# A change to a kernel

A Trainium2 kernel in Tile. Each change is traced through the code before it is run; then its result is given, and at the end why.

## The inputs

From the reference program:

~~~python
kernel_name = 'mk_conv_seq_d4_conv_nchw96_9845b7'
~~~

The reference program's inputs, by name, type and shape:

~~~text
x: float32 [64, 96, 28, 28]
L0_conv_r_w1: float32 [24, 96]
L0_conv_r_b1: float32 [24]
L0_conv_r_w2: float32 [4, 24]
L0_conv_r_b2: float32 [4]
L0_conv_exp_w: float32 [576, 96]
L0_conv_bn1_g: float32 [576]
L0_conv_bn1_b: float32 [576]
L0_conv_bn1_m: float32 [576]
L0_conv_bn1_v: float32 [576]
L0_conv_dw_w: float32 [4, 576, 5, 5]
L0_conv_bn2_g: float32 [576]
L0_conv_bn2_b: float32 [576]
L0_conv_bn2_m: float32 [576]
L0_conv_bn2_v: float32 [576]
L0_conv_se_w1: float32 [24, 576]
L0_conv_se_b1: float32 [24]
L0_conv_se_w2: float32 [576, 24]
L0_conv_se_b2: float32 [576]
L0_conv_pw_w: float32 [4, 96, 576]
L0_conv_bn3_g: float32 [96]
L0_conv_bn3_b: float32 [96]
L0_conv_bn3_m: float32 [96]
L0_conv_bn3_v: float32 [96]
L1_conv_w1: float32 [576, 96, 1, 1]
L1_conv_g1: float32 [576]
L1_conv_b1: float32 [576]
L1_conv_m1: float32 [576]
L1_conv_v1: float32 [576]
L1_conv_wd: float32 [576, 1, 3, 3]
L1_conv_g2: float32 [576]
L1_conv_b2: float32 [576]
L1_conv_m2: float32 [576]
L1_conv_v2: float32 [576]
L1_conv_w3: float32 [96, 576, 1, 1]
L1_conv_g3: float32 [96]
L1_conv_b3: float32 [96]
L1_conv_m3: float32 [96]
L1_conv_v3: float32 [96]
L2_conv_ln_g: float32 [96]
L2_conv_ln_b: float32 [96]
L2_conv_p1_w: float32 [96, 96]
L2_conv_p1_b: float32 [96]
L2_conv_p2_in_w: float32 [96, 96]
L2_conv_p2_in_b: float32 [96]
L2_conv_p2_dw_w: float32 [96, 1, 3, 3]
L2_conv_p2_dw_b: float32 [96]
L2_conv_A_log: float32 [96, 16]
L2_conv_Dp: float32 [96]
L2_conv_x_proj_w: float32 [38, 96]
L2_conv_dt_proj_w: float32 [96, 6]
L2_conv_dt_proj_b: float32 [96]
L2_conv_n2_g: float32 [96]
L2_conv_n2_b: float32 [96]
L2_conv_ca_w1: float32 [12, 96]
L2_conv_ca_b1: float32 [12]
L2_conv_ca_w2: float32 [96, 12]
L2_conv_ca_b2: float32 [96]
L3_conv_w1: float32 [576, 96, 1, 1]
L3_conv_g1: float32 [576]
L3_conv_b1: float32 [576]
L3_conv_m1: float32 [576]
L3_conv_v1: float32 [576]
L3_conv_wd: float32 [576, 1, 3, 3]
L3_conv_g2: float32 [576]
L3_conv_b2: float32 [576]
L3_conv_m2: float32 [576]
L3_conv_v2: float32 [576]
L3_conv_w3: float32 [96, 576, 1, 1]
L3_conv_g3: float32 [96]
L3_conv_b3: float32 [96]
L3_conv_m3: float32 [96]
L3_conv_v3: float32 [96]
~~~

## The kernel

This version passes the check below. Parts that the changes do not touch are left out, as marked.

~~~python
from contextlib import ExitStack
import numpy as np
import concourse.bass as bass
import concourse.tile as tile
from concourse import mybir
from concourse._compat import with_exitstack
F32 = mybir.dt.float32
AF = mybir.ActivationFunctionType
ALU = mybir.AluOpType
AX = mybir.AxisListType
PSUM = bass.MemoryType.PSUM
P = 128
C = 96
HID = 576
HW = 784
HALF = 392
NT = 5
E = 4
RH = 24
NS = 16
R = 6
MID = 12
SEQ = 196
LSEQ = 197
J = 3
NQ = 4
LP = 2 * LSEQ
NG = 9
# ... lines 29 to 31 left out
        self.parts, self.at, self.n = [], {}, 0
    def add(self, name, a):
        a = np.asarray(a, dtype=np.float32)
        self.at[name] = (self.n, a.shape)
# ... lines 36 to 39 left out
        at = 0
# ... lines 41 to 54 left out
    for k, key in zip("gbmv", (g, b, m, v)):
# ... lines 56 to 92 left out
    dw = np.zeros((96 + RH, E, 360), np.float32)
# ... lines 94 to 103 left out
    p.add("se_b2", _groups(q["se_b2"], 16))
# ... lines 105 to 117 left out
    p.add("dw", _taps(q["wd"].reshape(HID, 3, 3), 32).reshape(P, 18 * 6))
# ... lines 119 to 148 left out
PE, ACT, DVE, POOL, SP = "PE", "ACT", "DVE", "POOL", "SP"
EXP, LN, SILU = "exp", "ln", "silu"
# ... lines 151 to 157 left out
class Buf:
    def __init__(self, pool):
        self.pool, self.ap, self.users, self.left, self.end = pool, None, 0, 0, 0.0
    def __call__(self):
        return self.ap
class Op:
# ... lines 164 to 171 stand in the diff
    GRACE = {PE: 0.3, ACT: 0.2, DVE: 0.25, POOL: 0.25, SP: 0.0}
    def __init__(self, kernel):
        self.k = kernel
        self.ops = []
        self.writer, self.readers, self.latest = {}, {}, {}
        self.due = 0.0
    def buf(self, pool):
        return Buf(pool)
    def op(self, engine, cost, fn, r=(), w=(), due=None, table=None, nbytes=0, after=()):
        o = Op()
        o.engine, o.cost, o.fn, o.table, o.nbytes = engine, cost, fn, table, nbytes
        o.due = self.due if due is None else due
        o.n = len(self.ops)
        o.bufs = [b for b in (*r, *w) if isinstance(b, Buf)]
        o.allocs = []
        deps, order = set(), set()
        for key in r:
            if key in self.writer:
                deps.add(self.writer[key])
        for key in w:
            if key in self.writer:
                deps.add(self.writer[key])
            elif isinstance(key, Buf):
                o.allocs.append(key)
                if key.pool not in self.ANY_ORDER:
                    order.add(self.latest.get(key.pool, o))
                    self.latest[key.pool] = o
            deps.update(self.readers.get(key, ()))
        for key in after:
            order.update(self.readers.get(key, ()))
        for key in r:
            self.readers.setdefault(key, set()).add(o)
        for key in w:
            self.writer[key] = o
            self.readers[key] = set()
        deps.discard(o)
        order -= deps | {o}
        o.out, o.wait, o.ready = [], len(deps) + len(order), 0.0
        for d in deps:
            d.out.append((o, True))
        for d in order:
            d.out.append((o, False))
# ... lines 214 to 224 stand in the diff
        last = {}
        def place(o):
# ... lines 227 to 236 left out
        while left:
            best = None
            for e, q in queue.items():
# ... lines 240 to 253 left out
                key = lambda c: (c[1].due + (8.0 if c[1].table and c[1].table != table else 0.0), c[1].n)
# ... lines 255 to 263 left out
            if o.table and o.table != table:
                cost += self.TABLE
                table = o.table
            free[e] = end = t + cost
            if o.nbytes:
                dma = max(dma, t + 0.5) + o.nbytes / self.RATE
                end = dma + self.LAND
            o.end = end
            for b in o.allocs:
                s = slots[b.pool]
                i = min((i for i in range(len(s)) if s[i] is None or not s[i].left), key=lambda i: s[i].end if s[i] else 0.0)
                s[i] = b
# ... lines 276 to 286 stand in the diff
        self.span = max(free.values())
        self.free = free
    def emit(self, o, last):
# ... lines 290 to 305 left out
GRACE_KEYS = (PE, ACT, DVE, POOL, SP)
class Consts:
    def __init__(self, tile_, at):
        self.tile, self.at = tile_, at
    def __call__(self, name):
        off, shape = self.at[name]
        n = int(np.prod(shape[1:]))
        ap = self.tile[: shape[0], off : off + n]
        if len(shape) == 3:
            ap = ap.rearrange("p (a b) -> p a b", a=shape[1])
        elif len(shape) == 4:
# ... lines 317 to 326 stand in the diff
        B=(2, [P, 2, LP]),
        C=(2, [P, 2, LP]),
        dl=(3, [P, 2, LP]),
        du=(3, [P, 2, LP]),
        tmp=(2, [C, HALF]),
        dt=(1, [64 + R, HALF]),
        gs=(3, [C, 40]),
        expert=(2, [P, NG, C]),
# ... lines 335 to 343 stand in the diff
        b=(1, [P, 1024]),
    )
# ... lines 346 to 367 stand in the diff
        self.pools = {name: psum if name in ("ps", "y", "b") else work for name in self.POOLS}
        self.plan = None
    def take(self, pool, i):
        return self.pools[pool].tile(self.POOLS[pool][1], F32, tag=f"{pool}{i}", name=pool)
    def tile(self, shape, name):
        return self.cpool.tile(shape, F32, name=name)
# ... lines 374 to 378 left out
    def bn(self, c, name, eps, key):
# ... lines 380 to 382 left out
        scale = self.tile(shape, f"{key}_{name}s")
        bias = self.tile(shape, f"{key}_{name}b")
# ... lines 385 to 389 left out
    def fold_bn3(self, c, w3, eps):
        nc = self.nc
        inv, tmp = self.inv
# ... lines 393 to 396 left out
    def spread_taps(self, out, taps, mask):
        k, n = taps.shape
        cb = mask.shape[1]
        self.nc.gpsimd.tensor_tensor(
            out,
            taps.rearrange("k (n a) -> k n a", a=1).to_broadcast([k, n, cb]),
            mask.rearrange("k (a c) -> k a c", a=1).to_broadcast([k, n, cb]),
            ALU.mult,
        )
# ... lines 406 to 411 stand in the diff
            self.inv = tuple(fold.tile([P, C], F32, name=f"inv{i}", bufs=1) for i in range(2))
            self.bn1_0 = self.bn(c0, "bn1", 1e-3, "l0")
            self.bn2_0 = self.bn(c0, "bn2", 1e-3, "l0")
            _, self.b3_0 = self.bn(c0, "bn3", 1e-3, "l0")
            for e in range(E):
                t = fold.tile([P, NG, C], F32, name="expert")
# ... lines 418 to 421 left out
            for layer, c in ((1, c1), (3, c3)):
                k = f"l{layer}"
                bn1 = self.bn(c, "bn1", 1e-5, k)
                bn2 = self.bn(c, "bn2", 1e-5, k)
# ... lines 426 to 431 stand in the diff
        nc.scalar.activation(self.A, c2("A"), AF.Exp)
        nc.vector.tensor_scalar(self.A, self.A, -1.0, None, ALU.mult)
        self.D4 = self.tile([C, 1], "D4")
        nc.vector.tensor_scalar(self.D4, c2("Dp"), 4.0, None, ALU.mult)
        self.ncb2 = self.tile([C, 1], "ncb2")
        nc.vector.tensor_scalar(self.ncb2, c2("ca_b2"), -1.0, None, ALU.mult)
        self.hn = self.tile([C + 1, 2, 16, 16], "hn")
# ... lines 439 to 444 left out
        self.au = [(self.tile([C, 2, SEQ], f"a{i}"), self.tile([C, 2, SEQ], f"u{i}")) for i in range(2)]
# ... lines 446 to 453 left out
            nc.gpsimd.memset(t, 0.0)
        self.ex = [self.dpool.tile([HID, 2, 16, 32], F32, name=f"ex{i}") for i in range(3)]
# ... lines 456 to 469 stand in the diff
        nc, pl, x, ex = self.nc, self.plan, d["x"], d["ex"]
        w1 = d["c"]("w1")
        scale, bias = d["bn1"]
        def evict(dst, ps, t):
            dst = dst[:, ::-1] if d["k"] == 3 else dst
            nc.scalar.activation(
# ... lines 476 to 478 left out
                bias=bias[:, t : t + 1],
                scale=scale[:, t : t + 1],
# ... lines 481 to 503 left out
        ps, pad = pl.buf("ps"), self.hpad
# ... lines 505 to 519 left out
        pl.op(PE, 0.68, mm, r=d["keys"], w=[ps], after=["hpad"])
        pl.op(ACT, 0.68, lambda: evict(pad[:, :, :, 2:30], ps, 4), r=[ps], w=["hpad"], table=d["table"])
        pl.op(ACT, 0.7, store, r=["hpad"], w=[("ex", d["exkey"], 4)], nbytes=230000)
        yield
    def rows(self, d, rep, ch, n):
        nc, k, cb = self.nc, d["k"], d["cb"]
        src = d["ex"][ch : ch + n * cb].rearrange("(b c) o r w -> c b o (r w)", b=n)
        for i in range(k + 1):
            slot, row = i % 2, (i + (k == 3)) // 2
# ... lines 529 to 532 left out
    def load(self, d, u):
        nc, pl, k, cb, layer = self.nc, self.plan, d["k"], d["cb"], d["layer"]
# ... lines 535 to 538 left out
        rep, wd = pl.buf("rep"), pl.buf("wd")
        pl.op(
            SP, 0.4 * (k + 1), lambda: self.rows(d, rep, ch, n),
            r=[("ex", d["exkey"], ch // P)], w=[rep], nbytes=(k + 1) * cb * n * 1792,
        )
# ... lines 544 to 552 stand in the diff
        rep, wd = d["units"][u]
        scale, bias = d["bn2"]
        off = k // 2
        def conv(ps, lo, b, dx, o):
            w = wd()[: (k + 1) * cb].rearrange("k (n c) -> k n c", c=cb)
# ... lines 558 to 566 left out
        def evict(ps, at, acc, sums=None):
            d["accs"].append(acc)
            def f():
                kw = dict(accum_out=sums()[:, at : at + 1]) if sums else {}
                nc.scalar.activation(
                    acc(), ps()[:, :HALF], d["func"], bias=bias[:, at : at + 1], scale=scale[:, at : at + 1], **kw
                )
# ... lines 574 to 607 left out
    def project(self, d):
        nc, pl, accs = self.nc, self.plan, d["accs"]
        if d["layer"] == 0:
            wp = self.squeeze_excite(d)
            terms = lambda o: [(wp()[:, o, g], accs[g]()) for g in range(NG)]
        else:
            wp = "none"
# ... lines 615 to 618 left out
        for o in range(2):
            ps = pl.buf("ps")
            def mm(o=o, ps=ps):
                ts = terms(o)
                for i, (w, a) in enumerate(ts):
                    nc.tensor.matmul(ps()[:C, :HALF], w, a, start=(i == 0), stop=(i == len(ts) - 1))
            def add(o=o, ps=ps):
                xs = d["x"].rearrange("c (r o w) -> c o r w", o=2, w=28)[:, o]
                nc.vector.scalar_tensor_tensor(
                    xs, ps()[:C, :HALF].rearrange("c (r w) -> c r w", w=28), d["b3"], xs, ALU.add, ALU.add
                )
# ... lines 630 to 644 stand in the diff
        pl.op(
            PE, 0.2, lambda: nc.tensor.matmul(ps()[:RH, :1], c("r_w1"), rw()[:C, 9:10], start=True, stop=True),
# ... lines 647 to 680 stand in the diff
                    ps()[96 : 96 + RH, :1], c("se_w1")[:, g], sums()[:, g : g + 1], start=(g == 0), stop=(g == NG - 1)
                )
        pl.op(PE, 1.2, squeeze, r=[sums], w=[ps])
        pl.op(
            ACT, 0.26,
            lambda: nc.scalar.activation(
                z(), ps()[96 : 96 + RH, :1], AF.Silu, bias=c("se_b1")[96:], scale=1.0 / HW
            ),
            r=[ps], w=[sc], table=SILU,
        )
        def excite():
# ... lines 692 to 739 stand in the diff
            nxt = jobs[i + 1][0] if i + 1 < len(jobs) else ahead
            gen = None
            at = lambda f: start + length * f
            done = 0
            for u in range(units):
                pl.due = at(u / units) - 14.0
                self.load(d, u)
                pl.due = at(u / units)
                self.depthwise(d, u)
                if u == (1 if units == 5 else 2) and nxt:
                    gen = self.expand(nxt)
                    if nxt["layer"] == 0:
                        self.routing(nxt)
                if gen:
                    want = 5 * (u + 1) // units if u + 1 < units else 5
                    while done < want:
                        pl.due = at((u + 0.5) / units) - 3.0
                        next(gen)
                        done += 1
            start += length
            pl.due = start
# ... lines 761 to 772 stand in the diff
                nc.vector.bn_stats(st, imgs[i])
# ... lines 774 to 816 stand in the diff
                nc.tensor.matmul(
                    ps()[:C, :HALF],
                    c("dw")[:, k],
                    self.hn[:, :, k // 3 : k // 3 + 14, k % 3 : k % 3 + 14],
# ... lines 821 to 823 left out
        pl.op(PE, 6.0, taps, r=["hn"], w=[ps])
# ... lines 825 to 828 left out
        ps = pl.buf("ps")
        pl.op(
            PE, 0.68, lambda ps=ps: nc.tensor.matmul(ps()[:C, :HALF], c("p1"), inside[:C], start=True, stop=True),
# ... lines 832 to 834 left out
            ACT, 0.6, lambda ps=ps: nc.scalar.activation(flat(a), ps()[:C, :HALF], AF.Silu, bias=c("p1_b")),
            r=[ps], w=[q["akey"]], table=SILU,
        )
        ps, dt = pl.buf("ps"), pl.buf("dt")
# ... lines 839 to 842 left out
        pl.op(DVE, 0.56, lambda ps=ps: nc.vector.tensor_copy(dt()[64:], ps()[64 : 64 + R, :HALF]), r=[ps], w=[dt])
        cols = lambda t: t.rearrange("c q (w r) -> c q w r", w=14)
        def bc(ps=ps):
# ... lines 846 to 850 left out
        ps2 = pl.buf("ps")
        pl.op(
            PE, 0.68, lambda: nc.tensor.matmul(ps2()[:C, :HALF], c("wde")[64:], dt()[64:], start=True, stop=True),
            r=[dt], w=[ps2],
# ... lines 855 to 879 stand in the diff
        pl.op(
            ACT, 0.35, lambda: nc.scalar.dma_start(self.ddd[i2], self.dd.rearrange("c k i l -> c (k i l)")),
            r=["dd0", "dd1", "dd2", "dd3"], w=[("ddd", i2)], nbytes=605184,
        )
    def spread(self, pool, key, due, src):
        nc, pl = self.nc, self.plan
        t = pl.buf(pool)
        pl.op(SP, 0.4, lambda: nc.sync.dma_start(t(), src), r=[key], w=[t], nbytes=403456, due=due)
        return t
    def scans(self, q, at):
        nc, pl, c, i2 = self.nc, self.plan, self.c[2], q["i"]
# ... lines 891 to 894 left out
        def channels(k, j):
            v = self.ddd[i2][32 * j : 32 * j + 32, 2 * k * LP : 2 * (k + 1) * LP]
            return v.rearrange("c (a o l) -> c a o l", a=1, o=2).to_broadcast([32, 4, 2, LP])
        def collect(nq, hs):
            def f():
# ... lines 900 to 907 stand in the diff
                            v,
# ... lines 909 to 915 stand in the diff
            B = self.spread("B", ("bcd", i2), at(i) - 14.0, states(0, nq))
            if nq == 0:
                for j in range(J):
                    dl[j] = self.spread("dl", ("ddd", i2), at(j) - 14.0, channels(0, j))
                    du[j] = self.spread("du", ("ddd", i2), at(j) - 14.0, channels(1, j))
            Cs = self.spread("C", ("bcd", i2), at(i) - 10.0, states(32, nq))
            hs = []
            for j in range(J):
# ... lines 924 to 928 left out
                def decay(f=f, d=dl[j], a=self.A[:, i + j : i + j + 1]):
                    nc.scalar.activation(
                        f[:, :, :, :SEQ],
                        d().rearrange("p o (i l) -> p o i l", i=2)[:, :, :, :SEQ],
                        AF.Exp,
                        scale=a,
                    )
                pl.op(ACT, 0.95, decay, r=[dl[j]], w=[("decay", n)], table=EXP, due=pl.due - 5.0)
# ... lines 937 to 968 stand in the diff
    def tail(self, q):
        nc, pl, c, a, u = self.nc, self.plan, self.c[2], q["a"], q["u"]
        flat = lambda t: t.rearrange("c q l -> c (q l)")
        pl.op(
            DVE, 0.65,
# ... lines 974 to 1046 stand in the diff
@with_exitstack
# ... lines 1048 to 1068 stand in the diff
    from concourse.bass_utils import run_bass_kernel_spmd as _run
    nc = _bacc.Bacc("TRN2", target_bir_lowering=False, num_devices=1)
    packs = [pack_l0(inputs), pack_l1(inputs, 1), pack_l2(inputs), pack_l1(inputs, 3)]
    arrays = {"x_dram": np.ascontiguousarray(inputs["x"])}
    for i, p in enumerate(packs):
# ... lines 1074 to 1084 left out
~~~

## The check

Each version is built for the chip and then run in the instruction-level simulator with its race detector on. The run must end, and the outputs must be finite and agree with the reference within bounds. A version can fail by a data race, a semaphore race, a deadlock, NaN or inf, wrong values, a read of memory that it has not written, or a refusal by the build. The simulator fills memory that was never written with NaN and refuses most reads of bytes that still belong to an earlier tile. Tile gives a tile its slot at its first write; tiles of one tag take their slots in the order in which the code first writes them, while other ready work may be reordered; a deadlock over slots is found when the kernel is built.

## Change 1, to the kernel above

~~~diff
--- before.py
+++ after.py
@@ -164,8 +164,8 @@
     pass
 class Plan:
     AHEAD = 45.0
-    HOP = 0.12
-    LAND = 2.2
+    HOP = {PE: 1.0, DVE: 0.6, ACT: 0.4, POOL: 0.4, SP: 0.2}
+    LAND = 2.5
     RATE = 300e3
     TABLE = 1.28
     ANY_ORDER = ("ps", "gs")
@@ -214,11 +214,11 @@
         for b in set(o.bufs):
             b.left += 1
         self.ops.append(o)
-    def run(self):
-        free = dict.fromkeys(GRACE_KEYS, 0.0)
+    def run(self, start=0.0):
+        free = dict.fromkeys(GRACE_KEYS, start)
         slots = {name: [None] * n for name, n in self.k.slots.items()}
         queue = {e: [] for e in free}
-        table, dma, now, left = None, 0.0, 0.0, len(self.ops)
+        table, dma, left = None, start, len(self.ops)
         for o in self.ops:
             if not o.wait:
                 queue[o.engine].append(o)
@@ -276,11 +276,11 @@
                 b.ap = self.k.take(b.pool, i)
             for b in set(o.bufs):
                 b.left -= 1
-                b.end = max(b.end, end + self.HOP)
+                b.end = max(b.end, end + 0.2)
             for d, data in o.out:
                 d.wait -= 1
                 if data:
-                    d.ready = max(d.ready, end + (self.HOP if d.engine != e or o.nbytes else 0.0))
+                    d.ready = max(d.ready, end + (self.HOP[d.engine] if d.engine != e or o.nbytes else 0.0))
                 if not d.wait:
                     queue[d.engine].append(d)
             self.emit(o, last)
@@ -317,10 +317,10 @@
             ap = ap.rearrange("p (a b c) -> p a b c", a=shape[1], b=shape[2])
         return ap
 class Kernel:
-    T = 290.0
+    T = 165.0
     POOLS = dict(
         rep=(3, [P, 4, 14, 32]),
-        wd=(2, [P, 768]),
+        wd=(3, [P, 768]),
         acc=(12, [P, HALF]),
         h=(6, [P, 2, LP]),
         g=(2, [P, 2, LP]),
@@ -335,9 +335,9 @@
         wp=(1, [P, 2, NG, C]),
         kern=(2, [96, NG * 40]),
         rw=(3, [P, 16]),
-        hdb=(1, [RH, P + 1]),
+        hdb=(1, [RH, P]),
         sums=(3, [P, NG]),
-        sc=(2, [P, 3 * NG + 1]),
+        sc=(2, [P, 2 * NG + 1]),
         cz=(2, [C, 8]),
         ps=(5, [P, 512]),
         y=(1, [P, 512]),
@@ -346,22 +346,23 @@
     def __init__(self, ctx, tc, x, out, blobs, ats):
         self.tc, self.nc = tc, tc.nc
         nc = tc.nc
-        self.x = x.rearrange("(n s) c h w -> n c s (h w)", s=2)
-        self.out = out.rearrange("(n s) c h w -> n c s (h w)", s=2)
+        self.x = x.rearrange("n c h w -> n c (h w)")
+        self.out = out.rearrange("n c h w -> n c (h w)")
         pool = lambda name, bufs, **kw: ctx.enter_context(tc.tile_pool(name=name, bufs=bufs, **kw))
         self.cpool = pool("consts", 1)
         self.dpool = pool("dram", 1, space=bass.MemoryType.DRAM)
         *blobs, self.experts = blobs
         self.w3_0 = self.dpool.tile([E, P, NG * C], F32, name="w3_0")
+        self.taps = {l: self.dpool.tile([5, P, 768], F32, name=f"taps{l}") for l in (1, 3)}
         engines = (nc.sync, nc.scalar, nc.sync, nc.scalar)
         self.c = []
         for i, (blob, at) in enumerate(zip(blobs, ats)):
             t = self.cpool.tile([P, blob.shape[1]], F32, name=f"blob{i}")
             engines[i].dma_start(t, blob)
             self.c.append(Consts(t, at))
-        self.xt = [self.tile([C, 2, HW], f"x{i}") for i in range(2)]
-        nc.sync.dma_start(self.xt[0], self.x[0])
-        nc.sync.dma_start(self.xt[1], self.x[1])
+        self.xt = [self.tile([C, HW], f"x{i}") for i in range(4)]
+        for i in range(4):
+            nc.sync.dma_start(self.xt[i], self.x[i])
         self.setup()
         self.slots = {name: n for name, (n, _) in self.POOLS.items()}
         work, psum = pool("work", 1), pool("psum", 1, space=PSUM)
@@ -406,6 +407,8 @@
     def setup(self):
         nc = self.nc
         c0, c1, c2, c3 = self.c
+        self.eps = self.tile([C, 1], "eps")
+        nc.vector.memset(self.eps, 1e-5)
         self.mhalf = self.tile([P, C], "mhalf")
         nc.vector.memset(self.mhalf, -0.5)
         with self.tc.tile_pool(name="fold", bufs=2) as fold:
@@ -426,6 +429,22 @@
                 _, b3 = self.bn(c, "bn3", 1e-5, k)
                 self.fold_bn3(c, c("w3"), 1e-5)
                 self.ir[layer] = dict(c=c, bn1=bn1, bn2=bn2, b3=b3)
+                for u in range(5):
+                    n = 24 if u < 4 else 12
+                    t = fold.tile([P, 768], F32, name="taps")
+                    self.spread_taps(
+                        t[:, : 32 * n].rearrange("k (n c) -> k n c", c=32), c("dw")[:, 24 * u : 24 * u + n], c("mask")
+                    )
+                    nc.sync.dma_start(self.taps[layer][u][:, : 32 * n], t[:, : 32 * n])
+        with self.tc.tile_pool(name="fold_ps", bufs=1, space=PSUM) as fold:
+            ps = fold.tile([P, 512], F32, name="fold_ps")
+            nc.tensor.matmul(ps[:C, :1], c2("p1"), c2("ln_b"), start=True, stop=True)
+            nc.vector.tensor_tensor(c2("p1_b"), c2("p1_b"), ps[:C, :1], ALU.add)
+            ps = fold.tile([P, 512], F32, name="fold_ps2")
+            nc.tensor.matmul(ps[C : C + 1, :C], c2("ln_b"), c2("p2")[:C], start=True, stop=True)
+            nc.vector.tensor_tensor(c2("p2")[C:], c2("p2")[C:], ps[C : C + 1, :C], ALU.add)
+            for name in ("p1", "p2"):
+                nc.vector.tensor_scalar(c2(name)[:C], c2(name)[:C], c2("ln_g"), None, ALU.mult)
         p2 = c2("p2").rearrange("p (a o) -> p a o", a=1).to_broadcast([C + 1, 9, C])
         nc.vector.tensor_tensor(c2("dw"), c2("dw"), p2, ALU.mult)
         self.A = self.tile([P, NQ * J], "A")
@@ -456,14 +475,14 @@
         for t in self.ex:
             nc.sync.dma_start(t[4 * P :].rearrange("c o r w -> c (o r w)"), self.pads[0][:64].rearrange("c o r w -> c (o r w)"))
         self.npad = self.ndecay = 0
-    def job(self, layer, p, s, ex):
+    def job(self, layer, t, ex):
         if layer == 0:
             d = dict(c=self.c[0], bn1=self.bn1_0, bn2=self.bn2_0, b3=self.b3_0)
         else:
             d = self.ir[layer]
         k, cb, func, table = (5, 16, AF.Silu, SILU) if layer == 0 else (3, 32, AF.Relu, None)
         return dict(
-            d, layer=layer, x=self.xt[p][:, s], keys=[("x", p, s, h) for h in range(2)],
+            d, layer=layer, x=self.xt[t % 4], keys=[("x", t % 4, h) for h in range(2)],
             k=k, cb=cb, func=func, table=table, ex=self.ex[ex], exkey=ex, accs=[],
         )
     def expand(self, d):
@@ -544,9 +563,16 @@
         m = n * k * 2
         lanes = (k + 1) * cb
         def spread():
-            taps = d["kern"]()[:, 40 * u : 40 * u + 40] if layer == 0 else d["c"]("dw")[:, 24 * u : 24 * u + m]
-            self.spread_taps(wd()[:lanes, : m * cb].rearrange("k (n c) -> k n c", c=cb), taps, d["c"]("mask"))
-        pl.op(POOL, 0.2 + lanes and 0.0018 * m * cb + 0.2, spread, r=[d["kern"]] if layer == 0 else [], w=[wd])
+            self.spread_taps(
+                wd()[:lanes, : m * cb].rearrange("k (n c) -> k n c", c=cb), d["kern"]()[:, 40 * u : 40 * u + 40], d["c"]("mask")
+            )
+        if layer == 0:
+            pl.op(POOL, 1.45, spread, r=[d["kern"]], w=[wd])
+        else:
+            pl.op(
+                SP, 0.4, lambda: nc.sync.dma_start(wd()[:, : m * cb], self.taps[layer][u][:, : m * cb]),
+                w=[wd], nbytes=P * m * cb * 4,
+            )
         d.setdefault("units", {})[u] = rep, wd
     def depthwise(self, d, u):
         nc, pl, k, cb = self.nc, self.plan, d["k"], d["cb"]
@@ -630,15 +656,15 @@
             used = accs if d["layer"] == 0 else accs[o:8:2] + accs[8:]
             pl.op(PE, 0.67 * len(used), mm, r=[*used, wp], w=[ps])
             pl.op(DVE, 0.65, add, r=[ps, *d["keys"]], w=d["keys"])
-    def mix(self, out, rw, src, e):
+    def mix(self, out, acc, rw, src, e):
         nc = self.nc
         if e == 0:
-            nc.vector.tensor_scalar(out, src, rw[:, 0:1], None, ALU.mult)
+            nc.vector.tensor_scalar(acc, src, rw[:, 0:1], None, ALU.mult)
         else:
-            nc.vector.scalar_tensor_tensor(out, src, rw[:, e : e + 1], out, ALU.mult, ALU.add)
+            nc.vector.scalar_tensor_tensor(out if e == E - 1 else acc, src, rw[:, e : e + 1], acc, ALU.mult, ALU.add)
     def routing(self, d):
         nc, pl, c = self.nc, self.plan, d["c"]
-        rw, hdb, ps, pt = pl.buf("rw"), pl.buf("hdb"), pl.buf("ps"), pl.buf("ps")
+        rw, hdb, ps, pt, pk = pl.buf("rw"), pl.buf("hdb"), pl.buf("ps"), pl.buf("ps"), pl.buf("ps")
         kern = d["kern"] = pl.buf("kern")
         d["rw"] = rw
         pl.op(DVE, 0.97, lambda: nc.vector.tensor_reduce(rw()[:C, 9:10], d["x"], AX.X, ALU.add), r=d["keys"], w=[rw])
@@ -647,34 +673,37 @@
             r=[rw], w=[ps],
         )
         pl.op(
-            ACT, 0.26,
-            lambda: nc.scalar.activation(hdb()[:, P:], ps()[:RH, :1], AF.Relu, bias=c("r_b1"), scale=1.0 / HW),
+            ACT, 0.35,
+            lambda: nc.scalar.activation(
+                hdb(), ps()[:RH, :1].to_broadcast([RH, P]), AF.Relu, bias=c("r_b1"), scale=1.0 / HW
+            ),
             r=[ps], w=[hdb],
         )
-        pl.op(DVE, 0.37, lambda: nc.vector.tensor_copy(hdb()[:, :P], hdb()[:, P:].to_broadcast([RH, P])), r=[hdb], w=[hdb])
-        pl.op(
-            PE, 0.2, lambda: nc.tensor.matmul(pt()[:, :E], hdb()[:, :P], c("r_w2"), start=True, stop=True),
-            r=[hdb], w=[pt],
+        pl.op(
+            PE, 0.2, lambda: nc.tensor.matmul(pt()[:, :E], hdb(), c("r_w2"), start=True, stop=True), r=[hdb], w=[pt]
         )
         def top():
-            lg, m = rw()[:, 4:8], rw()[:, 8:9]
-            nc.vector.tensor_tensor(lg, pt()[:, :E], c("r_b2"), ALU.add)
+            lg, m = pt()[:, :E], rw()[:, 8:9]
+            nc.vector.tensor_tensor(lg, lg, c("r_b2"), ALU.add)
             nc.vector.tensor_reduce(m, lg, AX.X, ALU.max)
             nc.vector.tensor_scalar(lg, lg, m, None, ALU.subtract)
-        pl.op(DVE, 0.6, top, r=[pt], w=[rw])
-        pl.op(ACT, 0.21, lambda: nc.scalar.activation(rw()[:, 4:8], rw()[:, 4:8], AF.Exp), w=[rw], table=EXP)
+        pl.op(DVE, 0.6, top, w=[pt, rw])
+        pl.op(ACT, 0.21, lambda: nc.scalar.activation(pt()[:, :E], pt()[:, :E], AF.Exp), w=[pt], table=EXP)
         def weights():
-            lg, m = rw()[:, 4:8], rw()[:, 8:9]
+            lg, m = pt()[:, :E], rw()[:, 8:9]
             nc.vector.tensor_reduce(m, lg, AX.X, ALU.add)
             nc.vector.reciprocal(m, m)
             nc.vector.tensor_scalar(rw()[:, :4], lg, m, None, ALU.mult)
-        pl.op(DVE, 0.6, weights, w=[rw])
+        pl.op(DVE, 0.6, weights, r=[pt], w=[rw])
         for e in range(E):
-            pl.op(DVE, 0.8, lambda e=e: self.mix(kern(), rw()[:96], c("dw")[:96, e], e), r=[rw], w=[kern])
+            pl.op(
+                DVE, 0.55, lambda e=e: self.mix(kern(), pk()[:96, :360], rw()[:96], c("dw")[:96, e], e),
+                r=[rw], w=[pk] + ([kern] if e == E - 1 else []),
+            )
     def squeeze_excite(self, d):
         nc, pl, c = self.nc, self.plan, d["c"]
         sums, sc, ps, pt, wp = d["sums"], pl.buf("sc"), pl.buf("ps"), pl.buf("ps"), pl.buf("wp")
-        z = lambda: sc()[96 : 96 + RH, 3 * NG :]
+        z = lambda: sc()[96 : 96 + RH, 2 * NG :]
         def squeeze():
             for g in range(NG):
                 nc.tensor.matmul(
@@ -692,48 +721,54 @@
             w2 = c("dw").rearrange("k e n -> k (e n)")[96:, : NG * P].rearrange("k (g p) -> k g p", g=NG)
             for g in range(NG):
                 nc.tensor.matmul(pt()[:, g : g + 1], w2[:, g], z(), start=True, stop=True)
-        pl.op(PE, 1.2, excite, r=[sc], w=[pt])
-        pl.op(DVE, 0.2, lambda: nc.vector.tensor_tensor(sc()[:, :NG], pt()[:, :NG], c("se_b2"), ALU.add), r=[pt], w=[sc])
-        pl.op(ACT, 0.21, lambda: nc.scalar.activation(sc()[:, :NG], sc()[:, :NG], AF.Tanh, scale=0.5), w=[sc], table=SILU)
+        v = lambda: pt()[:, :NG]
+        pl.op(PE, 2.0, excite, r=[sc], w=[pt])
+        pl.op(DVE, 0.2, lambda: nc.vector.tensor_tensor(v(), v(), c("se_b2"), ALU.add), w=[pt])
+        pl.op(ACT, 0.21, lambda: nc.scalar.activation(v(), v(), AF.Tanh, scale=0.5), w=[pt], table=SILU)
         def gate():
-            nc.vector.tensor_scalar(sc()[:, :NG], sc()[:, :NG], 0.5, 0.5, ALU.mult, ALU.add)
+            nc.vector.tensor_scalar(v(), v(), 0.5, 0.5, ALU.mult, ALU.add)
             for o in range(2):
-                nc.vector.tensor_scalar(
-                    sc()[:, NG + o * NG : 2 * NG + o * NG], sc()[:, :NG], c("parity")[:, o : o + 1], None, ALU.mult
-                )
-        pl.op(DVE, 0.65, gate, w=[sc])
+                nc.vector.tensor_scalar(sc()[:, o * NG : o * NG + NG], v(), c("parity")[:, o : o + 1], None, ALU.mult)
+        pl.op(DVE, 0.6, gate, r=[pt], w=[sc])
         due = pl.due
+        parts = [(0, 5, pl.buf("ps")), (5, NG, pl.buf("ps"))]
+        flat = lambda bank, n: bank()[:, : n * C].rearrange("p (g o) -> p g o", g=n)
         for e in range(E):
             t = pl.buf("expert")
             pl.op(
                 SP, 0.4, lambda e=e, t=t: nc.sync.dma_start(t().rearrange("p g o -> p (g o)"), self.w3_0[e]),
                 w=[t], nbytes=442368, due=due - 15.0,
             )
-            pl.op(DVE, 1.1, lambda e=e, t=t: self.mix(wp()[:, 0], d["rw"](), t(), e), r=[t, d["rw"]], w=[wp], due=due - 8.0)
-        for o in (1, 0):
-            pl.op(
-                DVE, 1.06,
-                lambda o=o: nc.vector.tensor_tensor(
-                    wp()[:, o],
-                    wp()[:, 0],
-                    sc()[:, NG + o * NG : 2 * NG + o * NG].rearrange("p (g a) -> p g a", a=1).to_broadcast([P, NG, C]),
-                    ALU.mult,
-                ),
-                r=[sc], w=[wp],
-            )
+            for lo, hi, bank in parts:
+                acc = lambda bank=bank, n=hi - lo: flat(bank, n)
+                pl.op(
+                    DVE, 0.58, lambda e=e, t=t, acc=acc, lo=lo, hi=hi: self.mix(acc(), acc(), d["rw"](), t()[:, lo:hi], e),
+                    r=[t, d["rw"]], w=[bank], due=due - 4.0,
+                )
+        for o in range(2):
+            for lo, hi, bank in parts:
+                pl.op(
+                    DVE, 0.58,
+                    lambda o=o, lo=lo, hi=hi, bank=bank: nc.vector.tensor_tensor(
+                        wp()[:, o, lo:hi],
+                        flat(bank, hi - lo),
+                        sc()[:, o * NG + lo : o * NG + hi].rearrange("p (g a) -> p g a", a=1).to_broadcast([P, hi - lo, C]),
+                        ALU.mult,
+                    ),
+                    r=[sc, bank], w=[wp],
+                )
         return wp
     SHARE = {0: 1.5, 1: 1.0, 3: 1.0}
     def convs(self, base, span, jobs, first=None, ahead=None):
         pl = self.plan
         total = sum(self.SHARE[d["layer"]] for d, _ in jobs)
         start = base
-        if not first:
+        if first is None:
             pl.due = base
             for _ in self.expand(jobs[0][0]):
                 pass
-        if jobs[0][0]["layer"] == 0:
-            pl.due = base
-            self.routing(jobs[0][0])
+            if jobs[0][0]["layer"] == 0:
+                self.routing(jobs[0][0])
         for i, (d, after) in enumerate(jobs):
             length = span * self.SHARE[d["layer"]] / total
             units = NG if d["layer"] == 0 else 5
@@ -761,12 +796,12 @@
             self.project(d)
             if after:
                 after()
-    def group_norm(self, key, imgs, g, b, out):
+    def group_norm(self, key, imgs):
         nc, pl, ones = self.nc, self.plan, self.c[2]("ones")
         gs, ps = pl.buf("gs"), pl.buf("ps")
         col = lambda i: gs()[:, i : i + 2]
         mv = lambda: gs()[:, 12:16].rearrange("c (i k) -> c i k", k=2)
-        mu = lambda: ps()[:C, 0:2]
+        mu, va = lambda: ps()[:C, 0:2], lambda: ps()[:C, 2:4]
         def stats():
             for i in range(2):
                 st = gs()[:, 6 * i : 6 * i + 6]
@@ -774,43 +809,38 @@
                 nc.vector.bn_aggr(mv()[:, i], st)
         pl.op(DVE, 1.05, stats, r=key, w=[gs])
         pl.op(PE, 0.25, lambda: nc.tensor.matmul(mu(), ones, mv()[:, :, 0], start=True, stop=True), r=[gs], w=[ps])
-        def spread():
-            nc.vector.tensor_tensor(col(16), mv()[:, :, 0], mu(), ALU.subtract)
-            nc.vector.tensor_tensor(col(16), col(16), col(16), ALU.mult)
-            nc.vector.tensor_tensor(col(16), col(16), mv()[:, :, 1], ALU.add)
-        pl.op(DVE, 0.8, spread, r=[ps], w=[gs])
-        pl.op(PE, 0.25, lambda: nc.tensor.matmul(ps()[:C, 2:4], ones, col(16), start=True, stop=True), r=[gs], w=[ps])
-        pl.op(DVE, 0.2, lambda: nc.vector.tensor_scalar(col(18), ps()[:C, 2:4], 1e-5, None, ALU.add), r=[ps], w=[gs])
-        pl.op(
-            POOL, 0.7, lambda: nc.gpsimd.tensor_tensor(col(18), col(18), self.mhalf[:C, :2], ALU.pow), w=[gs]
-        )
-        def fold():
-            nc.vector.tensor_scalar(col(18), col(18), g, None, ALU.mult)
-            nc.vector.tensor_tensor(col(20), mu(), col(18), ALU.mult)
-            nc.vector.tensor_scalar(col(20), col(20), -1.0, b, ALU.mult, ALU.add)
-        pl.op(DVE, 0.65, fold, r=[ps], w=[gs])
-        out(gs, lambda: col(18), lambda: col(20))
-    def half(self, p, k):
-        s, h = divmod(k, 2)
-        x = self.xt[p][:, s].rearrange("c (r w) -> c r w", w=28)
-        a, u = self.au[k % 2]
+        pl.op(DVE, 0.17, lambda: nc.vector.tensor_tensor(col(16), mv()[:, :, 0], mu(), ALU.subtract), r=[ps], w=[gs])
+        pl.op(ACT, 0.24, lambda: nc.scalar.activation(col(16), col(16), AF.Square), w=[gs])
+        def second():
+            nc.tensor.matmul(va(), ones, col(16), start=True, stop=False)
+            nc.tensor.matmul(va(), ones, mv()[:, :, 1], start=False, stop=True)
+        pl.op(PE, 0.4, second, r=[gs], w=[ps])
+        inv = lambda: col(18)
+        pl.op(ACT, 0.24, lambda: nc.scalar.activation(inv(), va(), AF.Identity, bias=self.eps), r=[ps], w=[gs])
+        pl.op(POOL, 0.75, lambda: nc.gpsimd.tensor_tensor(inv(), inv(), self.mhalf[:C, :2], ALU.pow), w=[gs])
+        return gs, ps, mu, inv, lambda: col(20), lambda: col(22)
+    def half(self, t, h):
+        x = self.xt[t % 4].rearrange("c (r w) -> c r w", w=28)
+        a, u = self.au[h]
         return dict(
-            x=[x[:, 14 * h : 14 * h + 14, 14 * i : 14 * i + 14] for i in range(2)], xkey=("x", p, s, h),
-            a=a, u=u, akey=("a", k % 2), ukey=("u", k % 2), i=k % 2,
+            x=[x[:, 14 * h : 14 * h + 14, 14 * i : 14 * i + 14] for i in range(2)], xkey=("x", t % 4, h),
+            a=a, u=u, akey=("a", h), ukey=("u", h), i=h,
         )
     def head(self, q):
         nc, pl, c, i2 = self.nc, self.plan, self.c[2], q["i"]
         a, u = q["a"], q["u"]
         flat = lambda t: t.rearrange("c q l -> c (q l)")
         inside = self.hn[:, :, 1:15, 1:15]
-        def norm(gs, scale, bias):
-            def f():
-                for i in range(2):
-                    nc.scalar.activation(
-                        inside[:C, i], q["x"][i], AF.Identity, bias=bias()[:, i : i + 1], scale=scale()[:, i : i + 1]
-                    )
-            pl.op(ACT, 1.1, f, r=[gs, q["xkey"]], w=["hn"])
-        self.group_norm([q["xkey"]], q["x"], c("ln_g"), c("ln_b"), norm)
+        gs, ps, mu, scale, _, bias = self.group_norm([q["xkey"]], q["x"])
+        def affine():
+            nc.vector.scalar_tensor_tensor(bias(), mu(), -1.0, scale(), ALU.mult, ALU.mult)
+        def norm():
+            for i in range(2):
+                nc.scalar.activation(
+                    inside[:C, i], q["x"][i], AF.Identity, bias=bias()[:, i : i + 1], scale=scale()[:, i : i + 1]
+                )
+        pl.op(DVE, 0.2, affine, r=[ps], w=[gs])
+        pl.op(ACT, 1.1, norm, r=[gs, q["xkey"]], w=["hn"])
         ps = pl.buf("ps")
         def taps(ps=ps):
             for k in range(9):
@@ -855,25 +885,20 @@
         )
         inner = lambda k: self.dd[:, k, :, :SEQ]
         rows = lambda t: t.rearrange("c q (r w) -> c q w r", w=14)
-        ex, ln = pl.buf("tmp"), pl.buf("tmp")
+        ex, ln, ps3 = pl.buf("tmp"), pl.buf("tmp"), pl.buf("ps")
         img = lambda t: t.rearrange("c (q l) -> c q l", q=2)
-        pl.op(
-            ACT, 0.58, lambda: nc.scalar.activation(ex(), ps2()[:C, :HALF], AF.Abs, bias=c("dt_proj_b")), r=[ps2], w=[ex]
-        )
+        v, one = lambda: ps2()[:C, :HALF], lambda: ps3()[:C, :HALF]
+        pl.op(ACT, 0.58, lambda: nc.scalar.activation(ex(), v(), AF.Abs, bias=c("dt_proj_b")), r=[ps2], w=[ex])
         pl.op(ACT, 0.53, lambda: nc.scalar.activation(ex(), ex(), AF.Exp, scale=-1.0), w=[ex], table=EXP)
         pl.op(ACT, 0.53, lambda: nc.scalar.activation(ln(), ex(), AF.Ln, bias=1.0), r=[ex], w=[ln], table=LN)
-        pl.op(
-            ACT, 0.58,
-            lambda: nc.scalar.activation(inner(0), img(ps2()[:C, :HALF]), AF.Relu, bias=c("dt_proj_b")),
-            r=[ps2], w=["dd0"],
-        )
+        pl.op(ACT, 0.58, lambda: nc.scalar.activation(v(), v(), AF.Relu, bias=c("dt_proj_b")), w=[ps2])
         pl.op(ACT, 1.4, bc, r=[ps], w=["bc", ("bcd", i2)], nbytes=151296)
         def delta():
-            nc.vector.tensor_tensor(inner(0), inner(0), img(ln()), ALU.add)
-            nc.vector.tensor_scalar(ln(), ex(), 1.0, None, ALU.add)
-            nc.vector.scalar_tensor_tensor(ln(), ln(), 1.0, ex(), ALU.subtract, ALU.subtract)
-            nc.vector.tensor_tensor(inner(0), inner(0), img(ln()), ALU.subtract)
-        pl.op(DVE, 2.6, delta, r=[ex], w=["dd0", ln])
+            nc.vector.tensor_scalar(one(), ex(), 1.0, None, ALU.add)
+            nc.vector.scalar_tensor_tensor(one(), one(), 1.0, ex(), ALU.subtract, ALU.subtract)
+            nc.vector.tensor_tensor(ln(), v(), ln(), ALU.add)
+            nc.vector.tensor_tensor(inner(0), img(ln()), img(one()), ALU.subtract)
+        pl.op(DVE, 2.3, delta, r=[ex, ps2], w=["dd0", ln, ps3])
         pl.op(POOL, 0.85, lambda: nc.gpsimd.tensor_copy(cols(inner(1)), rows(inner(0))), r=["dd0"], w=["dd1"])
         pl.op(POOL, 1.0, lambda: nc.gpsimd.tensor_tensor(inner(2), inner(0), u, ALU.mult), r=["dd0", q["ukey"]], w=["dd2"])
         pl.op(POOL, 0.85, lambda: nc.gpsimd.tensor_copy(cols(inner(3)), rows(inner(2))), r=["dd2"], w=["dd3"])
@@ -900,8 +925,6 @@
                 for o in range(2):
                     for j in range(J):
                         v = hs[j]()[:, o].rearrange("p (i l) -> p i l", i=2)[:, :, :SEQ]
-                        if o:
-                            v = v.rearrange("p i (w r) -> p i r w", w=14)
                         nc.tensor.matmul(
                             y()[32 * j : 32 * j + 32, :HALF],
                             c("sel"),
@@ -909,7 +932,7 @@
                             start=(nq == 0 and o == 0),
                             stop=(nq == NQ - 1 and o == 1),
                         )
-            pl.op(PE, 2.1, f, r=hs, w=[y])
+            pl.op(PE, 1.4, f, r=hs, w=[y])
         dl, du = {}, {}
         for nq in range(NQ):
             i = nq * J
@@ -937,32 +960,37 @@
                 flat = lambda t: t.rearrange("p o l -> p (o l)")
                 ff = f.rearrange("p o i l -> p (o i l)")
                 pl.op(
-                    DVE, 1.2,
+                    DVE, 1.3,
                     lambda b=b, d=du[j], B=B: nc.vector.tensor_tensor(b()[:, : 2 * LP], flat(d()), flat(B()), ALU.mult),
                     r=[du[j], B], w=[b],
                 )
                 pl.op(
-                    DVE, 1.72,
+                    DVE, 1.78,
                     lambda b=b, h=h, ff=ff: nc.vector.tensor_tensor_scan(
                         flat(h()), ff, b()[:, : 2 * LP], 0.0, ALU.mult, ALU.add
                     ),
                     r=[b, ("decay", n)], w=[h],
                 )
                 pl.op(
-                    DVE, 1.72,
+                    DVE, 1.78,
                     lambda b=b, g=g, ff=ff: nc.vector.tensor_tensor_scan(
                         flat(g())[:, ::-1], ff[:, ::-1], b()[:, : 2 * LP][:, ::-1], 0.0, ALU.mult, ALU.add
                     ),
                     r=[b, ("decay", n)], w=[g],
                 )
                 pl.op(
-                    POOL, 1.95, lambda h=h, g=g: nc.gpsimd.tensor_tensor(flat(h()), flat(h()), flat(g()), ALU.add),
-                    r=[g], w=[h],
-                )
-                pl.op(
-                    POOL, 1.95, lambda h=h, Cs=Cs: nc.gpsimd.tensor_tensor(flat(h()), flat(h()), flat(Cs()), ALU.mult),
-                    r=[Cs], w=[h],
-                )
+                    POOL, 2.1, lambda h=h, g=g: nc.gpsimd.tensor_tensor(flat(g()), flat(h()), flat(g()), ALU.add),
+                    r=[h], w=[g],
+                )
+                def weigh(h=h, g=g, Cs=Cs):
+                    for o in range(2):
+                        part = lambda t: t()[:, o].rearrange("p (i l) -> p i l", i=2)[:, :, :SEQ]
+                        out, a, b = part(h), part(g), part(Cs)
+                        if o:
+                            out = out.rearrange("p i (r w) -> p i w r", w=14)
+                            a, b = (v.rearrange("p i (w r) -> p i w r", w=14) for v in (a, b))
+                        nc.gpsimd.tensor_tensor(out, a, b, ALU.mult)
+                pl.op(POOL, 2.15, weigh, r=[Cs, g], w=[h])
                 hs.append(h)
             pl.due = at(i + J) + 2.0
             collect(nq, hs)
@@ -974,73 +1002,98 @@
             lambda: nc.vector.scalar_tensor_tensor(flat(u), flat(u), self.D4, q["y"]()[:C, :HALF], ALU.mult, ALU.add),
             r=[q["y"]], w=[q["ukey"]],
         )
-        def norm(gs, scale, bias):
-            def f():
-                for i in range(2):
-                    nc.scalar.activation(
-                        u[:, i], u[:, i], AF.Identity, bias=bias()[:, i : i + 1], scale=scale()[:, i : i + 1]
-                    )
-            pl.op(ACT, 1.1, f, r=[gs], w=[q["ukey"]])
-        self.group_norm([q["ukey"]], [u[:, i] for i in range(2)], c("n2_g"), c("n2_b"), norm)
-        cz, ps = pl.buf("cz"), pl.buf("ps")
+        gs, ps, mu, inv, scale, bias = self.group_norm([q["ukey"]], [u[:, i] for i in range(2)])
+        room = lambda: ps()[:C, 6:8]
+        def affine():
+            nc.vector.scalar_tensor_tensor(room(), mu(), -1.0, inv(), ALU.mult, ALU.mult)
+            nc.vector.tensor_scalar(bias(), room(), c("n2_g"), c("n2_b"), ALU.mult, ALU.add)
+        pl.op(ACT, 0.24, lambda: nc.scalar.activation(scale(), inv(), AF.Copy, scale=c("n2_g")), w=[gs])
+        pl.op(DVE, 0.4, affine, w=[gs, ps])
+        cz, pa, pc = pl.buf("cz"), pl.buf("ps"), pl.buf("ps")
+        prod = lambda: pa()[:C, :HALF]
+        def norm():
+            for i in range(2):
+                nc.scalar.activation(
+                    prod()[:, i * SEQ : i * SEQ + SEQ],
+                    u[:, i],
+                    AF.Identity,
+                    bias=bias()[:, i : i + 1],
+                    scale=scale()[:, i : i + 1],
+                )
+        pl.op(ACT, 1.1, norm, r=[gs, q["ukey"]], w=[pa])
         def gated():
-            nc.vector.tensor_tensor(a, a, u, ALU.mult)
-            nc.vector.tensor_reduce(cz()[:, :2], a, AX.X, ALU.add)
-        pl.op(DVE, 1.15, gated, r=[q["ukey"]], w=[q["akey"], cz])
-        pl.op(PE, 0.25, lambda: nc.tensor.matmul(ps()[:MID, :2], c("ca1"), cz()[:, :2], start=True, stop=True), r=[cz], w=[ps])
+            nc.vector.tensor_tensor(prod(), prod(), flat(a), ALU.mult)
+            nc.vector.tensor_reduce(cz()[:, :2], prod().rearrange("c (q l) -> c q l", q=2), AX.X, ALU.add)
+        pl.op(DVE, 1.15, gated, r=[q["akey"]], w=[pa, cz])
+        pl.op(PE, 0.25, lambda: nc.tensor.matmul(pc()[:MID, :2], c("ca1"), cz()[:, :2], start=True, stop=True), r=[cz], w=[pc])
         pl.op(
             ACT, 0.25,
-            lambda: nc.scalar.activation(cz()[:MID, 2:4], ps()[:MID, :2], AF.Relu, bias=c("ca_b1"), scale=1.0 / SEQ),
-            r=[ps], w=[cz],
-        )
-        pl.op(
-            PE, 0.25, lambda: nc.tensor.matmul(ps()[:C, 2:4], c("ca2"), cz()[:MID, 2:4], start=True, stop=True), r=[cz], w=[ps]
+            lambda: nc.scalar.activation(cz()[:MID, 2:4], pc()[:MID, :2], AF.Relu, bias=c("ca_b1"), scale=1.0 / SEQ),
+            r=[pc], w=[cz],
+        )
+        pl.op(
+            PE, 0.25, lambda: nc.tensor.matmul(pc()[:C, 2:4], c("ca2"), cz()[:MID, 2:4], start=True, stop=True), r=[cz], w=[pc]
         )
         pl.op(
             ACT, 0.26,
-            lambda: nc.scalar.activation(cz()[:, 4:6], ps()[:C, 2:4], AF.Exp, bias=self.ncb2, scale=-1.0),
-            r=[ps], w=[cz], table=EXP,
+            lambda: nc.scalar.activation(pc()[:C, 4:6], pc()[:C, 2:4], AF.Exp, bias=self.ncb2, scale=-1.0),
+            w=[pc], table=EXP,
         )
         def gate():
-            g = cz()[:, 4:6]
-            nc.vector.tensor_scalar(g, g, 1.0, None, ALU.add)
-            nc.vector.reciprocal(g, g)
+            nc.vector.tensor_scalar(pc()[:C, 4:6], pc()[:C, 4:6], 1.0, None, ALU.add)
+            nc.vector.reciprocal(cz()[:, 4:6], pc()[:C, 4:6])
             for i, xq in enumerate(q["x"]):
                 nc.vector.scalar_tensor_tensor(
-                    xq, a[:, i].rearrange("c (r w) -> c r w", w=14), g[:, i : i + 1], xq, ALU.mult, ALU.add
-                )
-        pl.op(DVE, 1.2, gate, r=[q["akey"]], w=[cz, q["xkey"]])
-    def mamba(self, p, base, span):
+                    xq,
+                    prod()[:, i * SEQ : i * SEQ + SEQ].rearrange("c (r w) -> c r w", w=14),
+                    cz()[:, 4 + i : 5 + i],
+                    xq,
+                    ALU.mult,
+                    ALU.add,
+                )
+        pl.op(DVE, 1.3, gate, r=[pa, pc], w=[cz, q["xkey"]])
+    def mamba(self, t, base, span, more):
         pl = self.plan
-        qs = [self.half(p, k) for k in range(4)]
-        n = 4 * NQ * J
-        at = lambda i: base + span * i / n
-        for k, q in enumerate(qs):
-            self.scans(q, lambda i: at(k * NQ * J + i))
-            if k < 3:
-                pl.due = at(k * NQ * J + 1)
-                self.head(qs[k + 1])
-            pl.due = at((k + 1) * NQ * J) - 2.0
+        qs = [self.half(t, h) for h in range(2)]
+        n = NQ * J
+        at = lambda i: base + span * i / (2 * n)
+        for h, q in enumerate(qs):
+            self.scans(q, lambda i: at(h * n + i))
+            pl.due = at(h * n + 2)
+            if h == 0:
+                self.head(qs[1])
+            elif more:
+                yield
+                pl.due = at(h * n + 2)
+                self.head(self.half(t + 1, 0))
+            pl.due = at(h * n + n) - 2.0
             self.tail(q)
-    def front(self, p):
-        return [(self.job(0, p, 0, 2), None), (self.job(0, p, 1, 0), None), (self.job(1, p, 0, 1), None), (self.job(1, p, 1, 2), None)]
-    def back(self, p, store, load=None):
-        nc, pl = self.nc, self.plan
-        def after(s):
-            keys = [("x", p, s, h) for h in range(2)]
-            pl.op(SP, 0.4, lambda: nc.sync.dma_start(store[:, s], self.xt[p][:, s]), r=keys, nbytes=301056)
-            if load is not None:
-                pl.op(SP, 0.4, lambda: nc.sync.dma_start(self.xt[p][:, s], load[:, s]), w=keys, nbytes=301056)
-        return [(self.job(3, p, s, s), lambda s=s: after(s)) for s in range(2)]
-    def first(self, p):
-        return self.job(3, p, 0, 0)
-    def body(self, i, p, jobs, expanded, more=True):
-        base, span = i * self.T, self.T
-        self.mamba(p, base, span)
-        self.convs(base, span, jobs, first=expanded, ahead=self.first(p))
-        if more:
-            self.plan.due = base + span * 0.92
-            self.head(self.half(1 - p, 0))
+        yield
+    def slot(self, i, t, load, store, expanded=True, last=0):
+        nc, pl, base, span = self.nc, self.plan, i * self.T, self.T
+        keys = lambda t: [("x", t % 4, h) for h in range(2)]
+        m = self.mamba(t, base, span, last < 2)
+        next(m)
+        jobs = []
+        if last < 2:
+            jobs.append((self.job(1, t + 1, 0), None))
+        if last < 1:
+            jobs.append((self.job(0, t + 2, 1), None))
+        if store is not None:
+            jobs.append(
+                (self.job(3, t - 1, 2), lambda: pl.op(SP, 0.4, lambda: nc.sync.dma_start(store, self.xt[(t - 1) % 4]), r=keys(t - 1), nbytes=301056))
+            )
+        ahead = self.job(1, t + 2, 0) if last < 1 else None
+        follows = store is None
+        self.convs(base, span, jobs, first=expanded or None, ahead=None if follows else ahead)
+        if follows:
+            for _ in self.expand(ahead):
+                pass
+        if load is not None:
+            pl.due = base + span - 10.0
+            pl.op(SP, 0.4, lambda: nc.sync.dma_start(self.xt[(t + 3) % 4], load), w=keys(t + 3), nbytes=301056)
+        for _ in m:
+            pass
     def block(self):
         self.plan = Plan(self)
         return self.plan
@@ -1048,21 +1101,26 @@
 def mk_conv_seq_kernel(ctx, tc, x, out, blobs, ats):
     k = Kernel(ctx, tc, x, out, blobs, ats)
     n = k.x.shape[0]
-    at = lambda v, i: v[bass.ds(i, 1)].rearrange("n c s l -> (n c) s l")
+    at = lambda v, i: v[bass.ds(i, 1)].rearrange("n c l -> (n c) l")
     pl = k.block()
-    k.convs(0.0, 150.0, k.front(0))
-    pl.due = 120.0
+    k.convs(
+        -150.0, 150.0, [(k.job(0, 0, 1), None), (k.job(0, 1, 2), None), (k.job(1, 0, 1), None)], ahead=k.job(1, 1, 0)
+    )
+    pl.due = -20.0
     k.head(k.half(0, 0))
-    k.body(1, 0, k.front(1), False)
-    pl.run()
-    with tc.For_i(0, (n - 2) // 2, 1) as it:
+    k.slot(0, 0, None, None)
+    pl.run(-150.0)
+    with tc.For_i(0, (n - 4) // 4, 1) as it:
         pl = k.block()
-        k.body(0, 1, k.back(0, at(k.out, it * 2), at(k.x, it * 2 + 2)) + k.front(0), True)
-        k.body(1, 0, k.back(1, at(k.out, it * 2 + 1), at(k.x, it * 2 + 3)) + k.front(1), True)
+        for j in range(4):
+            k.slot(j, 1 + j, at(k.x, it * 4 + 4 + j), at(k.out, it * 4 + j))
         pl.run()
     pl = k.block()
-    k.body(0, 1, k.back(0, k.out[n - 2]), True, more=False)
-    k.convs(k.T, 60.0, k.back(1, k.out[n - 1]), first=True)
+    k.slot(0, 1, None, k.out[n - 4])
+    k.slot(1, 2, None, k.out[n - 3], last=1)
+    k.slot(2, 3, None, k.out[n - 2], expanded=False, last=2)
+    k.convs(3 * k.T, 30.0, [(k.job(3, 3, 0), None)])
+    pl.op(SP, 0.4, lambda: k.nc.sync.dma_start(k.out[n - 1], k.xt[3]), r=[("x", 3, h) for h in range(2)])
     pl.run()
 def kernel(**inputs):
     import concourse.bacc as _bacc
~~~

### Trace

1. Hunks in order.
 - `Plan`: `HOP` becomes a dict per engine, `LAND` becomes 2.5, and `run(start)` replaces the fixed start.
 - `POOLS`: `wd` 2→3 slots, `hdb` [24,128], `sc` 19 columns.
 - `__init__`: four `xt` [96,784] instead of two [96,2,784]; DRAM `taps`.
 - `setup`: `eps`, tap spreading to DRAM, a two-bank PSUM pool, `ln_g`/`ln_b` folded into `p1`, `p1_b`, `p2`.
 - `job`: index `t % 4`. `load`: layers 1 and 3 fetch `wd` by DMA.
 - `mix`, `routing`, `squeeze_excite`: scratch moves into `ps` banks.
 - `group_norm`, `head`, `tail`: affine split, scratch in `ps`.
 - `scans`: sum into `g`, product into `h`, transposition moved from the matmul read to the GpSimd write.
 - `mamba`, `slot` and the driver: one image per slot, with four slots per loop trip.

2. `Plan`. `self.HOP[d.engine]` is looked up with the five engine names, all present. `now` is no longer bound; lines 227 to 236 and 240 to 263 are left out, so its use there cannot be seen. The start of -150 enters only the planner's estimates, and with `o.ready` 0.0 it moves no operation's time.

3. Space. The `xt` total is unchanged (4×3136 bytes). `wd` adds 3072 bytes, while `sc` and `hdb` shrink. The `fold` pool's extra 2×3072 bytes are freed before `work` opens. The consts total cannot be formed, and growth is small. PSUM: 5 + 1 + 2 = 8 banks after `fold_ps` (2 banks) has closed. It fits.

4. Taps in DRAM. Setup writes `[:, : 32 * n]` with n = 24 for u < 4 and 12 for u = 4; 4×24+12 = 108 = 18×6. The read takes `m * cb` = 24×32 = 768, then 384 at the last unit if its m is 12, which the old slice `24*u : 24*u+m` of 108 columns requires. Lanes are 4×32 = 128, so every row is written. Both DMAs go through a pool tile, so Tile orders them.

5. Fold of the norm. `ps[:C,:1]` = p1ᵀ·ln_b is added to `p1_b`. `ps[C:C+1,:C]` = ln_bᵀ·p2[:C] is added to row 96. Is `p2` scaled too early? No: the scaling loop follows both matmuls, and the `dw` product follows the scaling. The output starts at partition 96 with one column, a legal column tile. The DVE operands both start at 96. Algebra: p(g·x̂+b) = (pg)x̂ + pb, as coded.

6. Two PSUM inputs on one VectorE instruction read the second as zeros, by the Trainium skill's PSUM page. Each changed DVE line:
 - `mix`: src in SBUF, acc in PSUM.
 - `top`: lg and `r_b2`.
 - `gate` in `squeeze_excite`: v with immediates or an SBUF scalar.
 - The `wp` product: bank and `sc`.
 - `delta`: one and ex; v and ln; ln and one.
 - `affine`: mu and scale or inv.
 - `gated`: prod and a. `gate` in `tail`: prod and xq.
 
 Each has one PSUM tensor. GpSimd touches only `gs`, `mhalf`, `h`, `g`, `Cs`, `wd`, `kern`, the `taps` tile of `setup` and the untouched SBUF operands, so the rule that GpSimd cannot reach PSUM holds.

7. `kern()` before allocation. For e = 0..2 `mix(kern(), ...)` passes `None`, since `kern` is in `w` only at e = 3. Is it dereferenced? `out if e == E - 1 else acc` picks acc, and e = 0 writes acc. At e = 3 the allocation precedes the call (`b.ap = self.k.take` before `emit`). In `routing`, `pk` is first written at e = 0, in full [96,360].

8. `squeeze_excite`. Banks hold 5×96 = 480 and 4×96 = 384 columns, both ≤ 512. z sits at column 18; the gates fill 0..17. `wp` is written for both o and all g. `v` is written by `gate` under `r=[pt]` only, but no other user of `pt` follows.

9. `group_norm`. mu is in columns 0:2, va in 2:4 of the same bank. The start flag of `second` clears bits over the whole bank; does mu survive? The PSUM page says only bits are cleared, not data, and mu is read by DVE afterwards without further accumulation. va is two matmuls with start then stop and nothing between them touches this bank through PE. The sum (mean−mu)² + var is the old formula. `eps` is set in setup.

10. `head` and `tail` names. `mu` closes over `group_norm`'s own ps, so the later `ps = pl.buf("ps")` in `head` does not rebind it. In `tail`, scale = inv·n2_g and bias = −mu·inv·n2_g + n2_b. `norm` writes all 392 columns of prod. `gate` writes `pc` 4:6 and reads it, then uses `cz` 4:6. `a` and `u` are now only read there, with akey and ukey declared.

11. `delta`. Abs reads ps2 before Relu overwrites it (reader dependency through `w=[ps2]`). ln = relu + log, then minus ((ex+1)−1−ex): the same correction as before.

12. `scans`. `weigh`: for o = 1 the output index is r·14+w while a and b are read at w·14+r, iterated (w,r) on both sides. The old matmul read position (r,w) from w·14+r, so the result is equal. Do output and input overlap? Output is `h`, inputs are `g` and `Cs`, so no. The sum into `g` is in place at the same addresses. `collect` waits on `h`.

13. Slot schedule. Prologue: layer 0 for images 0 and 1, layer 1 for 0, expansion of (1,1) into ex0. Slot t = 0: job1 for 1, job0 for 2, then expansion of (1,2) only after that project, as `follows` arranges. Trip 0, j = 0, t = 1: job1(2) ex0, job0(3) ex1, job3(0) ex2, store out[0], load x[4] into `xt[0]`. The load follows the store under the same keys. j = 3, t = 4: stores 3, loads 7. The next trip's t = 1 finds ex0 expanded for index 6 % 4 = 2, as needed. Shapes (n c) l match [96,784].

14. Last trips, with n = 64: fifteen trips store 0..59 and load 4..63. Epilogue slots store 60, 61, 62; after the last convs, 63 is stored from `xt[3]`. At `last=1`, job3(1) follows job1(3) with no ahead. At `last=2`, `expanded or None` is None, so job3 expands itself. `mamba` with more False reaches the final yield in the first `next`, so `for _ in m` ends cleanly. Otherwise the head for t+1 is placed after job1(t+1).

15. Holding of the five `ps` slots. Can chains block one another? `squeeze_excite` keeps two banks from its first mix while still needing ps and pt; `head` keeps ps2 until ps3 is granted; `tail` keeps pa until pc. Two + two (dt and ps2) + one could fill all five with every holder wanting another. Whether the planner reaches that depends on costs and on lines 240 to 263, which are left out. Emission itself follows the planner's order, and a slot is reused only when `left` is 0, so Tile's own slot order cannot cycle.

16. Operand forms. ACT `Copy` with a [96,1] scale is a pointer scale, which ACTIVATE takes. The stride-0 input to Relu is a plain access pattern. All PSUM writes are 4-byte.

17. Weighing. No printed line gives a race, stale read or wrong formula. The most dangerous new access is the reuse of mu after the second start flag; it closes on data being kept. The residual fault, possible but not shown, is exhaustion of the `ps` slots in the planner, a deadlock. The version is expected to pass.

Verdict before the run: it passes the check (chance of passing: 74 in 100).

### Result

The version passed the check.

## Why change 1 passed

A near version was refused by the build:

~~~text
ValueError: I-1539 (InstTensorTensor): ins[0], tensor 'ps_1516', is in PSUM, which the Pool engine (nc.gpsimd) cannot read or write, and the compiler refuses it. Issue this instruction on nc.vector or nc.scalar, or give it a tensor in SBUF
  line 1108, in mk_conv_seq_kernel: pl.run(-150.0)
  line 286, in run: self.emit(o, last)
  line 292, in emit: o.fn()
  line 820, in <lambda>: pl.op(POOL, 0.75, lambda: nc.gpsimd.tensor_tensor(inv(), va(), self.mhalf[:C, :2], ALU.pow), r=[ps], w=[gs])
~~~

From that version to this one:

~~~diff
--- before.py
+++ after.py
@@ -408,5 +408,5 @@
         nc = self.nc
         c0, c1, c2, c3 = self.c
-        self.eps = self.tile([C, 2], "eps")
+        self.eps = self.tile([C, 1], "eps")
         nc.vector.memset(self.eps, 1e-5)
         self.mhalf = self.tile([P, C], "mhalf")
@@ -814,9 +814,9 @@
         def second():
             nc.tensor.matmul(va(), ones, col(16), start=True, stop=False)
-            nc.tensor.matmul(va(), ones, mv()[:, :, 1], start=False, stop=False)
-            nc.tensor.matmul(va(), ones, self.eps, start=False, stop=True)
+            nc.tensor.matmul(va(), ones, mv()[:, :, 1], start=False, stop=True)
         pl.op(PE, 0.4, second, r=[gs], w=[ps])
         inv = lambda: col(18)
-        pl.op(POOL, 0.75, lambda: nc.gpsimd.tensor_tensor(inv(), va(), self.mhalf[:C, :2], ALU.pow), r=[ps], w=[gs])
+        pl.op(ACT, 0.24, lambda: nc.scalar.activation(inv(), va(), AF.Identity, bias=self.eps), r=[ps], w=[gs])
+        pl.op(POOL, 0.75, lambda: nc.gpsimd.tensor_tensor(inv(), inv(), self.mhalf[:C, :2], ALU.pow), w=[gs])
         return gs, ps, mu, inv, lambda: col(20), lambda: col(22)
     def half(self, t, h):
@@ -1085,5 +1085,9 @@
             )
         ahead = self.job(1, t + 2, 0) if last < 1 else None
-        self.convs(base, span, jobs, first=expanded or None, ahead=ahead)
+        follows = store is None
+        self.convs(base, span, jobs, first=expanded or None, ahead=None if follows else ahead)
+        if follows:
+            for _ in self.expand(ahead):
+                pass
         if load is not None:
             pl.due = base + span - 10.0
~~~

The change moves many small intermediates into PSUM banks: logits, gates, the mixing sums and the products. The variance was already in `ps()[:C, 2:4]` before the change, where VectorE brought it to `col(18)` of `gs` ahead of the power. The place where this breaks most easily is the inverse square root in `group_norm`, because `ALU.pow` runs on `nc.gpsimd`.

The passing version puts ScalarE between the two. `nc.scalar.activation(inv(), va(), AF.Identity, bias=self.eps)` reads PSUM, adds epsilon and writes `col(18)` of `gs`, which is SBUF. Then `nc.gpsimd.tensor_tensor(inv(), inv(), self.mhalf[:C, :2], ALU.pow)` has only SBUF operands, and `r=[ps], w=[gs]` followed by `w=[gs]` orders the two.

The near version added epsilon with a third matmul over a two-column `eps` and gave `va()` straight to GpSimd. The message names exactly that: `ins[0]`, tensor `'ps_1516'`, "is in PSUM, which the Pool engine (nc.gpsimd) cannot read or write", raised from that lambda through `emit`. The rule is in the message and equally in the Trainium skill's PSUM page, so the two agree. The bias needs one column per partition, hence `eps` of [96, 1].

The other GpSimd operands printed in the change are `gs`, `h`, `g`, `Cs`, `kern`, `wd`, `self.dd`, `u`, the `taps` tile of `setup` and SBUF constants, so the refusal has no second site there.

On a chip. No chip run of this version is shown, and a pass in the simulator leaves that open.

The trace in hindsight. The forecast was right. Step 6 decided it: it lists the GpSimd operands, finds none in PSUM, and finds one PSUM tensor per VectorE instruction. Step 9 quotes no line of the ScalarE copy that makes this true.

Step 10 is false in "`a` and `u` are now only read there": the first operation of `tail` still writes `flat(u)` with `self.D4`, under `w=[q["ukey"]]`. Only the later normalisation stopped writing `u`.

Step 6 promises each changed DVE line but leaves out, among others, `weights`, the `col(16)` subtraction and the adds in `setup`; each of these has one PSUM tensor as well.

Step 15 counts `dt` among the `ps` slots, but `dt` has its own pool in SBUF; the bank that can be held beside `ps2` is the `ps` that `bc` reads.

Step 17 is false in calling the reuse of `mu` after the second start flag a new access: the old `fold` also read `mu()` after a `start=True` matmul into `ps()[:C, 2:4]`.

Recounted and sound: 8 PSUM banks, 108 tap columns, 480 and 384 bank columns, and fifteen loop trips with n = 64, as the printed shape of `x` gives it.

Steps 2 and 15 rested on left-out planner lines. The pass settles both for this build: no unbound `now` was met, and the five `ps` slots did not lock up.

To carry over. When a change moves intermediates from SBUF into PSUM, list every `nc.gpsimd` instruction that consumes them and check that a ScalarE or VectorE instruction first brings the value back to SBUF.
